# A change to a kernel

A Trainium2 kernel in raw Bass. Each change is traced through the code before it is run; then its result is given, and at the end why.

## The inputs

The reference program's inputs, by name, type and shape:

~~~text
x: float32 [1, 2048, 256]
ctx_1024: float32 [1, 1601, 256]
_lenS2: int32 [1]
L0_xattn_ln_g: float32 [256]
L0_xattn_ln_b: float32 [256]
L0_xattn_Wq: float32 [256, 1024]
L0_xattn_bq: float32 [1024]
L0_xattn_Wk: float32 [256, 1024]
L0_xattn_bk: float32 [1024]
L0_xattn_Wv: float32 [256, 1024]
L0_xattn_bv: float32 [1024]
L0_xattn_Wo: float32 [1024, 256]
L0_xattn_bo: float32 [256]
L0_ffn_gate_w: float32 [8, 256]
L0_ffn_w1: float32 [8, 512, 256]
L0_ffn_w2: float32 [8, 256, 512]
L0_ffn_w3: float32 [8, 512, 256]
~~~

## The kernel

This version passes the check below. Parts that the changes do not touch are left out, as marked.

~~~python
from contextlib import ExitStack
import concourse.bass as bass
from concourse import mybir
P = 128
F32 = mybir.dt.float32
BF16 = mybir.dt.bfloat16
I32 = mybir.dt.int32
U32 = mybir.dt.uint32
ALU = mybir.AluOpType
ACT = mybir.ActivationFunctionType
AX_X = mybir.AxisListType.X
S, D, H, HD = 2048, 256, 16, 64
L = 1601
E, FF = 8, 512
EPS = 1e-5
DT = D // P
KT = -(-L // P)
LP = KT * P
ST = S // P
PAIRS = H // 2
QC = 512
CH = S // QC
QT = QC // P
VW = 2 * HD + 1
BLOCKS = 2 * CH
LAG = 2
PRING = 4
QK_UNITS = 8
FT = FF // P
WC = 2 * DT * FF + FT * D
# ... lines 31 to 38 stand in the diff
        self.gsize = [2] * (kt // 2) + [1] * (kt % 2)
        self.groups = len(self.gsize)
# ... lines 41 to 62 left out
    def parts_of(self, s):
        i, m = divmod(s, self.groups)
        ahead, at = (2, m - self.groups + 2) if m >= self.groups - 2 else (1, m + 2)
# ... lines 66 to 80 left out
    def unit_block(self, u):
        kind, c = divmod(u, 4)
        n = (QC, self.kc)[kind]
        return kind, slice(c * n, (c + 1) * n), n
def for_key_count(engine, length, program):
    count = engine.value_load(length)
    def choose(plans):
        if len(plans) == 1:
            program(Plan(plans[0]))
            return
        with engine.If(count <= plans[0] * P):
            program(Plan(plans[0]))
        with engine.Else():
            choose(plans[1:])
    choose(KEY_TILES)
def need(eng, sem, index, per, count, least=0):
    if isinstance(index, int):
        if per * index + count > 0:
            eng.wait_ge(sem, per * index + count)
    else:
        assert per * least + count > 0
        eng.wait_ge(sem, index * per + count)
def hi_half(ap):
# ... lines 104 to 110 stand in the diff
        def maker(stack):
            def sb(name, shape, dt=F32):
                return stack.enter_context(nc.sbuf_tensor(name, shape, dt))
            def pb(name, shape, dt=F32):
                return stack.enter_context(nc.psum_tensor(name, shape, dt))
            return sb, pb
        sb, _ = maker(whole)
        cst = sb("cst", [P, 2 * P + KT + E + E * E + ST + MT])
        zeroed = sem("slots_zeroed")
        zeros = sb("zeros", [P, RW])
        ident_b = sb("ident_b", [P, P], BF16)
# ... lines 122 to 126 left out
        rank8 = cst[:, P + KT:P + KT + 8]
        with ExitStack() as upto_attend:
            sb, _ = maker(upto_attend)
            XH = sb("XH", [P, DT, S], BF16)
            XL = sb("XL", [P, DT, S], BF16)
            CHI = sb("CHI", [P, DT, LP], BF16)
            CLO = sb("CLO", [P, DT, LP], BF16)
# ... lines 134 to 146 left out
def prepare(nc, sem, maker, have):
    x, ctx_in, length, g, b = (have[k] for k in ("x", "ctx_in", "length", "g", "b"))
    rope, keypos, consts, cst = (have[k] for k in ("rope", "keypos", "consts", "cst"))
    zeros = have["zeros"]
# ... lines 151 to 154 left out
    XH, XL, CHI, CLO, ropeq, ropek, invalid, validc, ident_b, eps_col, ident = (have[k] for k in (
        "XH", "XL", "CHI", "CLO", "ropeq", "ropek", "invalid", "validc", "ident_b", "eps_col", "ident"))
    NT = KT + ST
    with ExitStack() as ctx:
        sb, pb = maker(ctx)
# ... lines 160 to 169 left out
        groups = [(r, t, min(t + GN, z)) for r, (a, z) in enumerate(rounds) for t in range(a, z, GN)]
# ... lines 171 to 210 left out
        with nc.Block() as block:
# ... lines 212 to 225 left out
            def _(act):
# ... lines 227 to 237 left out
                def scale(n):
                    hi, lo, d, t, k, at = turns[n]
# ... lines 240 to 243 left out
                def high(n):
                    hi, lo, d, t, k, at = turns[n]
# ... lines 246 to 374 left out
def attend(nc, sem, maker, have):
    XH, XL, CHI, CLO, ropeq, ropek, invalid, validc, ident_b = (have[k] for k in (
        "XH", "XL", "CHI", "CLO", "ropeq", "ropek", "invalid", "validc", "ident_b"))
# ... lines 378 to 382 left out
    x_slots, zeros, zeroed = (have[k] for k in ("x_slots", "zeros", "zeroed"))
    with ExitStack() as ctx:
        sb, pb = maker(ctx)
# ... lines 386 to 440 left out
        with nc.Block() as block:
# ... lines 442 to 640 left out
            def _(dve):
                def program(pl):
# ... lines 643 to 691 left out
                    def slot(p, s, last):
# ... lines 693 to 740 left out
            def _(pool):
                def program(pl):
# ... lines 743 to 745 left out
                    def sines(pair, u, least=0):
                        kind, cols, n = pl.unit_block(u)
# ... lines 748 to 750 left out
                    def sums(pair, u, least=0):
                        kind, cols, n = pl.unit_block(u)
# ... lines 753 to 756 left out
                    def qk_lo(pair, u, least=0):
                        kind, cols, n = pl.unit_block(u)
# ... lines 759 to 761 left out
                    def low(p, s):
                        g = pl.gsize[s % pl.groups]
                        need(pool, exp_done, p, BLOCKS * pl.kt, pl.tiles_of(s)[-1][0] + 1 + 2)
                        pool.tensor_tensor(prob_lo[:, s % PRING, 0:g, :], prob[:, s % PRING, 0:g, :],
                                           hi_half(prob[:, s % PRING, 0:g, :])[:, :, 1::2], ALU.subtract).then_inc(lo_pool, 1)
# ... lines 767 to 773 left out
                    def output(p, i):
                        need(pool, rden_made, p, BLOCKS, i + 1)
                        need(pool, o_stored[i % 2], p, 16 * BLOCKS // 2, 16 * (i // 2 + 1))
                        pool.tensor_tensor(o_out[:, i % 2, :, :], o_raw[:, i % 2, :, 0:HD], rden[:, i % 2, :].unsqueeze(2).to_broadcast([P, QT, HD]),
                                           ALU.mult).then_inc(o_made, 1)
                    def slot(p, s, last):
# ... lines 780 to 793 left out
                    pool.sem_inc(o_made, 2)
# ... lines 795 to 809 left out
            def _(sp):
                def program(pl):
                    def swap(pair, u, least=0):
                        kind, cols, n = pl.unit_block(u)
# ... lines 814 to 818 left out
                    def load_q(pair, a):
                        need(sp, qk_lo_made, pair, QK_UNITS, 4, 0 if isinstance(pair, int) else 1)
                        r = slice(a * HD, (a + 1) * HD)
# ... lines 822 to 824 left out
                    def load_k(pair, a):
                        need(sp, qk_lo_made, pair, QK_UNITS, 8, 0 if isinstance(pair, int) else 1)
                        n = pl.kt * P
                        r = slice(a * HD, (a + 1) * HD)
                        sp.dma_start(K1[a][0:HD, 0:n], next_hi[1][r, 0:n]).then_inc(k_loaded[a], 16)
                        sp.dma_start(K1[a][HD:P, 0:n], next_lo[1][r, 0:n]).then_inc(k_loaded[a], 16)
                        sp.dma_start(K2[a][0:HD, 0:n], next_hi[1][r, 0:n]).then_inc(k_loaded[a], 16)
# ... lines 832 to 841 stand in the diff
                        rows = o_dram[c * QC:(c + 1) * QC, :].rearrange("(t p) d -> p t d", p=P)
                        sp.dma_start(rows[:, :, bass.ds(p * P + a * HD, HD)], o_out[:, i % 2, :, :]).then_inc(o_stored[i % 2], 16)
                    def pair(p, last):
# ... lines 845 to 861 stand in the diff
                            load_q(p + 1, 1)
                            load_k(p + 1, 1)
                            load_v(p + 1, 1)
                    for i in range(2):
                        sp.sem_inc(o_stored[i], 16)
# ... lines 867 to 874 left out
                    for i in range(2):
                        sp.wait_ge(o_stored[i], 16 + 16 * PAIRS * BLOCKS // 2)
                for_key_count(sp, length, program)
def experts(nc, sem, maker, have):
    x, gate, w_exp, o_dram, out, wo_hi, wo_lo, bob = (have[k] for k in (
        "x", "gate", "w_exp", "o_dram", "out", "wo_hi", "wo_lo", "bob"))
    ident, ident_b, eps_col, rank8, cst, x_slots, zeroed = (have[k] for k in (
        "ident", "ident_b", "eps_col", "rank8", "cst", "x_slots", "zeroed"))
    with ExitStack() as both:
        sb, _ = maker(both)
        x1 = sb("x1", [P, ST, D])
        yrows = sb("yrows", [P, ST, RW])
# ... lines 887 to 900 stand in the diff
    J = H * HD // P
    with ExitStack() as ctx:
        sb, pb = maker(ctx)
# ... lines 904 to 916 left out
        wp = [pb(f"wp{i}", [P, 512]) for i in range(2)]
        yt = pb("yt", [P, 4, P])
        gp = pb("gp", [P, 512])
        o_loaded = [sem("o_loaded0"), sem("o_loaded1")]
        x_in_loaded = [sem(f"x_in_loaded{c}") for c in range(CH)]
# ... lines 922 to 924 left out
        wp_ready, x1_made, st_made, mv_made, sd_made, rs_made, nm_made = (sem(n) for n in (
            "wp_ready", "x1_made", "st_made", "mv_made", "sd_made", "rs_made", "nm_made"))
        yt_ready, yf_made, y_hi_made, y_lo_made, gp_ready, gp_read = (sem(n) for n in (
# ... lines 928 to 933 stand in the diff
        with nc.Block() as block:
            @block.sync
            def _(sp):
# ... lines 937 to 940 left out
                for c in range(CH):
                    sp.wait_ge(x1_made, QT * (c + 1))
                    sp.dma_start(out[0, c * QC:(c + 1) * QC, :].rearrange("(t p) d -> p t d", p=P),
                                 x1[:, c * QT:(c + 1) * QT, :]).then_inc(x1_stored, 16)
            @block.scalar
            def _(act):
                def load_x(c):
                    act.dma_start(x1[:, c * QT:(c + 1) * QT, :],
                                  x[0, c * QC:(c + 1) * QC, :].rearrange("(t p) d -> p t d", p=P)).then_inc(x_in_loaded[c], 16)
                load_x(0)
# ... lines 951 to 956 stand in the diff
                    t = step
# ... lines 958 to 962 left out
                    t = step - 2
# ... lines 964 to 966 left out
                    t = step - 4
                    if 0 <= t < ST:
# ... lines 969 to 972 left out
                        act.activation(yrows[:, t, 0:D].bitcast(BF16)[:, 0:D], normed[:, t % 2, :], ACT.Copy).then_inc(y_hi_made, 1)
                    n = step
                    if n < 2 * E:
                        act.wait_ge(we_loaded[n % WS], 16 * (n // WS + 1))
                        act.activation(half(we_hi, n), we32[:, n % WS, :], ACT.Copy).then_inc(we_hi_made, 1)
                        if n + 2 < 2 * E:
                            if n + 2 >= WS:
                                act.wait_ge(we_lo_made, n + 3 - WS)
# ... lines 981 to 988 stand in the diff
                        pool.wait_ge(we_hi_made, n + 1)
                        pool.tensor_tensor(half(we_lo, n), we32[:, n % WS, :], half(we_hi, n), ALU.subtract).then_inc(we_lo_made, 1)
                    t = step - 4
# ... lines 992 to 1001 stand in the diff
                        if t % QT == 0:
                            dve.wait_ge(x_in_loaded[t // QT], 16)
                        dve.tensor_tensor(x1[:, t, :], x1[:, t, :], bob[:], ALU.add).then_inc(bias_added, 1)
                        dve.wait_ge(bias_added, t + 1)
                        dve.wait_ge(wp_ready, t + 1)
                        dve.tensor_tensor(x1[:, t, :], wp[t % 2][:, 0:D], x1[:, t, :], ALU.add).then_inc(x1_made, 1)
                        dve.wait_ge(x1_made, t + 1)
                        dve.bn_stats(stats[:, t % 2, :], x1[:, t, :]).then_inc(st_made, 1)
                        dve.wait_ge(st_made, t + 1)
                        dve.bn_aggr(mv[:, t % 2, :], stats[:, t % 2, :]).then_inc(mv_made, 1)
                    t = step
                    if t < ST:
                        dve.wait_ge(oh_made, t + 1)
                        dve.tensor_tensor(OL[:, t % 2, :, :], ot[t % 2][:].rearrange("p b k c -> p (b k) c"), OH[:, t % 2, :, :],
                                          ALU.subtract).then_inc(ol_made, 1)
                    t = step - 3
                    if 0 <= t < ST:
                        dve.wait_ge(sd_made, t + 1)
                        dve.reciprocal(rstd[:, t % 2:t % 2 + 1], std[:, t % 2:t % 2 + 1]).then_inc(rs_made, 1)
                        dve.wait_ge(rs_made, t + 1)
                        if t >= 2:
                            dve.wait_ge(yt_ready, t - 1)
# ... lines 1024 to 1035 stand in the diff
                        pe.wait_ge(o_loaded[t % 2], 16 * (t // 2 + 1))
# ... lines 1037 to 1041 left out
                    t = step - 1
                    if 0 <= t < ST:
                        pe.wait_ge(ol_made, t + 1)
                        if t >= 2:
                            pe.wait_ge(x1_made, t - 1)
                        steps = [(z, w, j) for j in range(J) for z, w in ((OH, wo_hi), (OH, wo_lo), (OL, wo_hi))]
# ... lines 1048 to 1053 stand in the diff
                        if t >= 1:
# ... lines 1055 to 1058 left out
                    t = step - 5
                    if 0 <= t < ST:
                        pe.wait_ge(yf_made, t + 1)
                        if t == 0:
# ... lines 1063 to 1105 stand in the diff
        hid = sb("hid", [P, 2, FF])
        hid_lo = sb("hid_lo", [P, 2, FF], BF16)
        hT = sb("hT", [P, 2, 2, FT, P], BF16)
        y_out = sb("y_out", [P, TURN, D])
        p1 = pb("p1", [P, FF])
        p3 = pb("p3", [P, FF])
# ... lines 1112 to 1121 stand in the diff
        xt_ready, xt_made = sem("xt_ready"), sem("xt_made")
# ... lines 1123 to 1127 left out
        ht_hi_made, ht_lo_made = sem("ht_hi_made"), sem("ht_lo_made")
# ... lines 1129 to 1135 stand in the diff
        with nc.Block() as block:
            @block.sync
            def _(sp):
                def load(i, q=0):
                    if not isinstance(q, int) or i >= TURN:
                        need(sp, xt_ready, q, TURN, i - TURN + 1)
# ... lines 1142 to 1152 stand in the diff
                    load(i)
                body(turn, sp)
            @block.scalar
            def _(act):
# ... lines 1157 to 1160 left out
                def results(i, q=0):
# ... lines 1162 to 1166 left out
                    act.activation(y_out[:, i % TURN, :], py[i % 2][:, 0:D], ACT.Identity,
                                   scale=x_in[:, i % TURN, D + 1:D + 2]).then_inc(y_made, 1)
                def turn(q, tiles_, last):
                    for j in tiles_:
                        silu(j, q)
# ... lines 1172 to 1179 stand in the diff
            @block.gpsimd
            def _(pool):
                def store(i):
                    pool.wait_ge(x_tile[i % TURN], 16 * (i // TURN + 1))
                    pool.wait_ge(y_made, i + 1 + 2)
                    if i >= 1:
                        pool.wait_ge(y_stored[(i - 1) % TURN], 16 * ((i - 1) // TURN + 1))
# ... lines 1187 to 1275 stand in the diff
                def hidden(i, q=0):
                    need(dve, silu_made, q, TURN, i + 1)
                    need(dve, up3_ready, q, TURN, i + 1)
                    dve.tensor_tensor(hid[:, i % 2, :], act_s[:, i % 2, :], p3[:], ALU.mult).then_inc(hid_made, 1)
                def low(i, q=0):
                    need(dve, hid_made, q, TURN, i + 1 + 1)
                    dve.tensor_tensor(hid_lo[:, i % 2, :], hid[:, i % 2, :], hi_half(hid[:, i % 2, :])[:, 1::2],
                                      ALU.subtract).then_inc(hid_lo_made, 1)
# ... lines 1284 to 1287 left out
                def turn(q, tiles_, last):
                    for j in tiles_:
                        turn_low(j - 1, q)
                        hidden(j, q)
                        if not last or j + 1 < tiles_.stop:
                            turn_x(j + 1, q)
# ... lines 1294 to 1305 stand in the diff
                low(0)
                body(turn, dve)
                turn_low(MT - 1)
            @block.tensor
            def _(pe):
                def turn_x(i, q=0):
                    need(pe, x_tile[i % TURN], q, 16, 16 * (i // TURN + 1))
                    need(pe, xt_made, q, TURN, i)
                    for h in range(2):
                        for d in range(DT):
                            ins = pe.transpose(pxt[:, h, d, :], x_in[:, i % TURN, :].bitcast(BF16)[:, (h * DT + d) * P:(h * DT + d + 1) * P], ident_b[:])
                    ins.then_inc(xt_ready, 1)
                def up(expert, which, i, q=0):
# ... lines 1319 to 1324 left out
                    for n, (h, w, d) in enumerate(steps):
                        at = which * W3 + d * FF
# ... lines 1327 to 1339 left out
                def down(expert, i, q=0):
# ... lines 1341 to 1343 left out
                    for f in range(FT):
                        for n, (h, w) in enumerate(((0, we_hi), (0, we_lo), (1, we_hi))):
                            at = W2 + f * D
# ... lines 1347 to 1350 left out
                def turn(q, tiles_, last):
                    def owner_of(j):
                        return pe.value_load(owner[0:1, bass.ds(q * TURN + j, 1)], min_val=0, max_val=E - 1)
                    before, mine = owner_of(0), owner_of(1)
                    for j in tiles_:
                        up(mine, 0, j, q)
                        turn_hidden(j - 1, q)
                        up(mine, 1, j, q)
                        if not last or j + 1 < tiles_.stop:
                            turn_x(j + 1, q)
                        down(before, j - 1, q)
# ... lines 1362 to 1375 stand in the diff
                up(first, 0, 0)
# ... lines 1377 to 1379 left out
                turn_hidden(MT - 1)
                down(pe.value_load(owner[0:1, MT - 1:MT], min_val=0, max_val=E - 1), MT - 1)
# ... lines 1382 to 1424 left out
~~~

## The check

Each version is built for the chip and then run in the instruction-level simulator with its race detector on. The run must end, and the outputs must be finite and agree with the reference within bounds. A version can fail by a data race, a semaphore race, a deadlock, NaN or inf, wrong values, a read of memory that it has not written, or a refusal by the build. The simulator fills memory that was never written with NaN and refuses most reads of bytes that still belong to an earlier tile.

## Change 1, to the kernel above

~~~diff
--- before.py
+++ after.py
@@ -31,8 +31,9 @@
 MT = (2 * S + E * (P - 1)) // P
 KEY_TILES = (10, 11, 12, 13)
 RW = D + 2
-CLEAR_ROWS = -(-MT // (PAIRS - 1)) * P
-CLEAR_STEP = (MT * P - CLEAR_ROWS) // (PAIRS - 2)
+SLOT_ROWS = E * S + P
+CLEARS = SLOT_ROWS // P
+PAIR_CLEARS = -(-CLEARS // (PAIRS - 1))
 class Plan:
     def __init__(self, kt):
         self.kt = kt
@@ -104,7 +105,7 @@
     return ap.bitcast(BF16)
 def build(nc, x, ctx_in, length, g, b, w_pairs, b_pairs, bv_cols, wo, bo, gate, w_exp, rope, keypos, consts, out):
     o_dram = nc.dram_tensor("attention_out", [S, H * HD], F32, kind="Internal").ap()
-    x_slots = nc.dram_tensor("expert_inputs", [MT * P, RW], F32, kind="Internal").ap()
+    x_slots = nc.dram_tensor("expert_inputs", [SLOT_ROWS, RW], F32, kind="Internal").ap()
     with ExitStack() as whole:
         def sem(name):
             return whole.enter_context(nc.semaphore(name))
@@ -832,10 +833,10 @@
                     def load_v(pair, a):
                         need(sp, v_lo_made, pair, pl.v_units, pl.v_units, 0 if isinstance(pair, int) else 1)
                         sp.dma_start(VV[a][:, 0:pl.kt, :], next_v[:, a, 0:pl.kt, :]).then_inc(v_loaded[a], 16)
-                    def clear(p):
-                        some = bass.ds(p * CLEAR_STEP, CLEAR_ROWS)
-                        sp.dma_start(x_slots[some, :].rearrange("(t p) c -> p t c", p=P),
-                                     zeros[:].unsqueeze(1).to_broadcast([P, CLEAR_ROWS // P, RW])).then_inc(zeroed, 16)
+                    def clear(p, k):
+                        n = p * PAIR_CLEARS + k
+                        if k < PAIR_CLEARS and n < CLEARS:
+                            sp.dma_start(x_slots[n * P:(n + 1) * P, :], zeros[:]).then_inc(zeroed, 16)
                     def store(p, i):
                         a, c = set_of(i)
                         need(sp, o_made, p, BLOCKS, i + 1 + 2)
@@ -845,17 +846,19 @@
                         for s in range(LAG, BLOCKS * pl.groups + LAG):
                             if s % pl.groups == 1 and s > pl.groups:
                                 store(p, s // pl.groups - 1)
-                            if not last and s == pl.groups - 1:
-                                clear(p)
                             if last:
                                 continue
                             for u in range(QK_UNITS):
                                 if s == pl.hook_slot(u):
                                     swap(p + 1, u, 1)
+                                    clear(p, 2 * u)
+                                    clear(p, 2 * u + 1)
                             if s == pl.hook_slot(6) + 1:
                                 load_q(p + 1, 0)
                             if s == pl.hook_slot(9) + 1:
                                 load_k(p + 1, 0)
+                                for k in range(2 * QK_UNITS, PAIR_CLEARS):
+                                    clear(p, k)
                             if s == pl.hook_slot(12) + 1:
                                 load_v(p + 1, 0)
                         if not last:
@@ -887,14 +890,56 @@
         we_hi = sb("we_hi", [P, E, WC], BF16)
         we_lo = sb("we_lo", [P, E, WC], BF16)
         logits = sb("logits", [P, ST, E])
+        g8 = [sb(f"g8_{i}", [P, QT, E]) for i in range(3)]
+        pick = [sb(f"pick{i}", [P, QT, E]) for i in range(2)]
+        top = sb("top", [P, 4, QT])
+        ew = sb("ew", [P, 4, QT])
+        chosen = sb("chosen", [P, ST, E], BF16)
+        before_b = sb("before_b", [P, P], BF16)
+        ones_b = sb("ones_b", [P, P], BF16)
+        region = sb("region", [P, E])
+        count = sb("count", [P, E])
+        filled = sb("filled", [P, E, ST])
+        tiles = sb("tiles", [P, 4, E])
+        tri = sb("tri", [P, E, E])
+        slot_of = sb("slot_of", [P, QT, E])
+        slot_f = sb("slot_f", [P, 4, QT])
+        slot = sb("slot", [P, 2, ST], U32)
+        first_low = sb("first_low", [P, 2, QT])
+        ew_part = sb("ew_part", [P, 4, QT])
+        high_weight = sb("high_weight", [P, ST])
+        ended = sb("ended", [1, MT, E])
+        skipped = sb("skipped", [1, MT, E - 1])
+        owner_f = sb("owner_f", [1, 2, MT])
+        owner = sb("owner", [1, MT], I32)
+        scatter_f = sb("scatter_f", [1, 2, MT])
+        scatters = sb("scatters", [1, MT], I32)
+        row_f = sb("row_f", [1, 3, MT])
+        tile_row = sb("tile_row", [1, MT], I32)
         x1_stored = sem("x1_stored")
+        high_weighted, high_weights_set = sem("high_weighted"), sem("high_weights_set")
+        scattered_low, scattered_high = sem("scattered_low"), sem("scattered_high")
+        owner_made = sem("owner_made")
         project_out(nc, sem, maker, locals())
         mixture(nc, sem, maker, locals())
 def project_out(nc, sem, maker, have):
     x, gate, o_dram, ident, eps_col, x1, yrows, logits, cst, out, x1_stored = (have[k] for k in (
         "x", "gate", "o_dram", "ident", "eps_col", "x1", "yrows", "logits", "cst", "out", "x1_stored"))
-    at = 2 * P + KT + E + E * E
-    first_row, partition = cst[:, at:at + ST], cst[:, P:P + 1]
+    rank8, x_slots, zeroed = (have[k] for k in ("rank8", "x_slots", "zeroed"))
+    g8, pick, top, ew, chosen, before_b, ones_b, region, count, filled, tiles, tri = (have[k] for k in (
+        "g8", "pick", "top", "ew", "chosen", "before_b", "ones_b", "region", "count", "filled", "tiles", "tri"))
+    slot_of, slot_f, slot, first_low, ew_part, high_weight, ended, skipped, owner_f, owner = (have[k] for k in (
+        "slot_of", "slot_f", "slot", "first_low", "ew_part", "high_weight", "ended", "skipped", "owner_f", "owner"))
+    scatter_f, scatters, row_f, tile_row = (have[k] for k in ("scatter_f", "scatters", "row_f", "tile_row"))
+    high_weighted, high_weights_set, scattered_low, scattered_high, owner_made = (have[k] for k in (
+        "high_weighted", "high_weights_set", "scattered_low", "scattered_high", "owner_made"))
+    at = P + KT + E
+    rows_before = cst[:, at:at + P]
+    experts_before = cst[:, at + P:at + P + E * E]
+    multiples = cst[:, at + P + E * E:at + P + E * E + ST]
+    tile_numbers = cst[:, at + P + E * E + ST:at + P + E * E + ST + MT]
+    first_row, partition = multiples, cst[:, P:P + 1]
+    row_weights = yrows[:, :, D + 1]
     w_exp, we_hi, we_lo = (have[k] for k in ("w_exp", "we_hi", "we_lo"))
     HALF = WC // 2
     wo_hi, wo_lo, bob = (have[k] for k in ("wo_hi", "wo_lo", "bob"))
@@ -928,6 +973,12 @@
             "yt_ready", "yf_made", "y_hi_made", "y_lo_made", "gp_ready", "gp_read"))
         we_loaded = [sem(f"we_loaded{i}") for i in range(WS)]
         we_hi_made, we_lo_made = sem("we_hi_made"), sem("we_lo_made")
+        routed, picked, exp_made, chosen_made, pc_ready, pc_read, counted, slots_made, low_weighted = (sem(n) for n in (
+            "routed", "picked", "exp_made", "chosen_made", "pc_ready", "pc_read", "counted", "slots_made", "low_weighted"))
+        pc = gp[:, E:E + ST * E]
+        counts = wp[0][:, 0:E]
+        def batch(c):
+            return slice(c * QT, (c + 1) * QT)
         def half(w, n):
             return w[:, n // 2, (n % 2) * HALF:(n % 2 + 1) * HALF]
         STEPS = ST + 5
@@ -951,6 +1002,9 @@
                 act.dma_start(gate_sb[:], gate).then_inc(gate_loaded, 16)
                 def load_half(n):
                     act.dma_start(we32[:, n % WS, :], w_exp[n // 2, :, (n % 2) * HALF:(n % 2 + 1) * HALF]).then_inc(we_loaded[n % WS], 16)
+                def exponential(c):
+                    act.wait_ge(routed, c + 1)
+                    act.activation(ew[:, 0, :], top[:, 2, :], ACT.Exp).then_inc(exp_made, 1)
                 load_half(0)
                 load_half(1)
                 for step in range(STEPS):
@@ -981,8 +1035,28 @@
                             load_half(n + 2)
                     if step % QT == 0 and step // QT + 1 < CH:
                         load_x(step // QT + 1)
+                    if step >= 2 * QT + 1 and (step - 1) % QT == 0:
+                        exponential((step - 1) // QT - 2)
+                exponential(CH - 1)
             @block.gpsimd
             def _(pool):
+                def scatter_low(c):
+                    if c == 0:
+                        pool.wait_ge(zeroed, 16 * CLEARS)
+                    pool.wait_ge(slots_made, c + 1)
+                    pool.wait_ge(low_weighted, c + 1)
+                    pool.wait_ge(y_lo_made, QT * (c + 1))
+                    for t in range(c * QT, (c + 1) * QT):
+                        pool.indirect_dma_start(x_slots, bass.IndirectOffsetOnAxis(slot[:, 0, t:t + 1], 0),
+                                                yrows[:, t, :], None).then_inc(scattered_low, 16)
+                def scatter_high(c):
+                    pool.wait_ge(scattered_low, 16 * QT * (c + 1))
+                    pool.wait_ge(high_weighted, c + 1)
+                    pool.tensor_copy(row_weights[:, batch(c)], high_weight[:, batch(c)]).then_inc(high_weights_set, 1)
+                    pool.wait_ge(high_weights_set, c + 1)
+                    for t in range(c * QT, (c + 1) * QT):
+                        pool.indirect_dma_start(x_slots, bass.IndirectOffsetOnAxis(slot[:, 1, t:t + 1], 0),
+                                                yrows[:, t, :], None).then_inc(scattered_high, 16)
                 for step in range(STEPS):
                     n = step
                     if n < 2 * E:
@@ -992,10 +1066,90 @@
                     if 0 <= t < ST:
                         pool.wait_ge(y_hi_made, t + 1)
                         pool.tensor_tensor(yrows[:, t, 0:D].bitcast(BF16)[:, D:2 * D], normed[:, t % 2, :], yrows[:, t, 0:D].bitcast(BF16)[:, 0:D], ALU.subtract).then_inc(y_lo_made, 1)
+                    if step >= 2 * QT + 2 and step % QT == 2:
+                        scatter_low(step // QT - 2)
+                    if step >= 3 * QT and step % QT == 0:
+                        scatter_high(step // QT - 3)
+                scatter_low(CH - 1)
             @block.vector
             def _(dve):
+                chain = [0]
+                def then(ins):
+                    chain[0] += 1
+                    ins.then_inc(picked, 1)
+                    dve.wait_ge(picked, chain[0])
+                def choose(c):
+                    ranks = rank8.unsqueeze(1).to_broadcast([P, QT, E])
+                    left = logits[:, batch(c), :]
+                    dve.wait_ge(gp_read, QT * (c + 1))
+                    for k in range(2):
+                        def wide(row):
+                            return top[:, row, :].unsqueeze(2).to_broadcast([P, QT, E])
+                        then(dve.tensor_reduce(top[:, k, :], left, AX_X, ALU.max))
+                        then(dve.tensor_tensor(g8[0][:], left, wide(k), ALU.is_ge))
+                        then(dve.tensor_tensor(g8[1][:], g8[0][:], ranks, ALU.mult))
+                        then(dve.tensor_reduce(top[:, 3, :], g8[1][:], AX_X, ALU.max))
+                        then(dve.tensor_tensor(pick[k][:], g8[1][:], wide(3), ALU.is_equal))
+                        if k == 0:
+                            then(dve.scalar_tensor_tensor(out=g8[2][:], in0=pick[0][:], scalar=-3e38, in1=left,
+                                                          op0=ALU.mult, op1=ALU.add))
+                            left = g8[2][:]
+                    dve.tensor_tensor(chosen[:, batch(c), :], pick[0][:], pick[1][:], ALU.add).then_inc(chosen_made, 1)
+                    dve.tensor_tensor(top[:, 2, :], top[:, 1, :], top[:, 0, :], ALU.subtract).then_inc(routed, 1)
+                def place(c):
+                    dve.wait_ge(pc_ready, c + 1)
+                    dve.tensor_tensor(slot_of[:], pc[:, c * QT * E:(c + 1) * QT * E].rearrange("p (t e) -> p t e", e=E),
+                                      region[:].unsqueeze(1).to_broadcast([P, QT, E]), ALU.add).then_inc(pc_read, 1)
+                    dve.wait_ge(pc_read, c + 1)
+                    for k in range(2):
+                        then(dve.tensor_tensor(g8[k][:], slot_of[:], pick[k][:], ALU.mult))
+                        then(dve.tensor_reduce(slot_f[:, k, :], g8[k][:], AX_X, ALU.add))
+                    then(dve.tensor_tensor(slot_f[:, 2, :], slot_f[:, 0, :], slot_f[:, 1, :], ALU.min))
+                    then(dve.tensor_tensor(slot_f[:, 3, :], slot_f[:, 0, :], slot_f[:, 1, :], ALU.max))
+                    dve.tensor_copy(slot[:, :, batch(c)], slot_f[:, 2:4, :]).then_inc(slots_made, 1)
+                def weights(c):
+                    dve.wait_ge(exp_made, c + 1)
+                    then(dve.tensor_scalar(ew[:, 1, :], ew[:, 0, :], 1.0, None, ALU.add))
+                    then(dve.reciprocal(ew[:, 2, :], ew[:, 1, :]))
+                    then(dve.tensor_tensor(ew[:, 3, :], ew[:, 0, :], ew[:, 2, :], ALU.mult))
+                    then(dve.tensor_tensor(first_low[:, 0, :], slot_f[:, 0, :], slot_f[:, 1, :], ALU.is_lt))
+                    then(dve.tensor_tensor(first_low[:, 1, :], slot_f[:, 0, :], slot_f[:, 1, :], ALU.is_gt))
+                    for k, (into, done) in enumerate(((row_weights[:, batch(c)], low_weighted), (high_weight[:, batch(c)], high_weighted))):
+                        for m in range(2):
+                            then(dve.tensor_tensor(ew_part[:, 2 * k + m, :], ew[:, 2 + m, :], first_low[:, (k + m) % 2, :], ALU.mult))
+                        dve.tensor_tensor(into, ew_part[:, 2 * k, :], ew_part[:, 2 * k + 1, :], ALU.add).then_inc(done, 1)
+                    dve.wait_ge(high_weighted, c + 1)
+                def owners():
+                    dve.wait_ge(counted, 1)
+                    then(dve.tensor_copy(count[:], counts))
+                    then(dve.tensor_tensor(filled[:], count[:].unsqueeze(2).to_broadcast([P, E, ST]),
+                                           multiples.unsqueeze(1).to_broadcast([P, E, ST]), ALU.is_gt))
+                    then(dve.tensor_reduce(tiles[:, 0, :], filled[:], AX_X, ALU.add))
+                    then(dve.tensor_tensor(tri[:], tiles[:, 0, :].unsqueeze(1).to_broadcast([P, E, E]),
+                                           experts_before.rearrange("p (a b) -> p a b", b=E), ALU.mult))
+                    then(dve.tensor_reduce(tiles[:, 1, :], tri[:], AX_X, ALU.add))
+                    then(dve.tensor_tensor(tiles[:, 2, :], tiles[:, 1, :], tiles[:, 0, :], ALU.add))
+                    then(dve.tensor_scalar(tiles[:, 3, :], tiles[:, 0, :], -float(P), float(S), ALU.mult, ALU.add))
+                    then(dve.tensor_tensor(ended[:], tile_numbers[0:1, :].unsqueeze(2).to_broadcast([1, MT, E]),
+                                           tiles[0:1, 2, :].unsqueeze(1).to_broadcast([1, MT, E]), ALU.is_ge))
+                    then(dve.tensor_reduce(owner_f[:, 0, :], ended[:], AX_X, ALU.add))
+                    then(dve.tensor_scalar(owner_f[:, 1, :], owner_f[:, 0, :], float(E - 1), None, ALU.min))
+                    then(dve.tensor_copy(owner[:], owner_f[:, 1, :]))
+                    then(dve.tensor_tensor(skipped[:], ended[:, :, 0:E - 1],
+                                           tiles[0:1, 3, 0:E - 1].unsqueeze(1).to_broadcast([1, MT, E - 1]), ALU.mult))
+                    then(dve.tensor_reduce(row_f[:, 0, :], skipped[:], AX_X, ALU.add))
+                    then(dve.scalar_tensor_tensor(out=row_f[:, 1, :], in0=tile_numbers[0:1, :], scalar=float(P), in1=row_f[:, 0, :],
+                                                  op0=ALU.mult, op1=ALU.add))
+                    then(dve.tensor_scalar(row_f[:, 2, :], row_f[:, 1, :], float(E * S), None, ALU.min))
+                    then(dve.tensor_copy(tile_row[:], row_f[:, 2, :]))
+                    then(dve.tensor_scalar(scatter_f[:, 0, :], tile_numbers[0:1, :], tiles[0:1, 2, 0:1], None, ALU.is_ge))
+                    then(dve.tensor_scalar(scatter_f[:, 1, :], scatter_f[:, 0, :], 1.0, None, ALU.add))
+                    dve.tensor_copy(scatters[:], scatter_f[:, 1, :]).then_inc(owner_made, 1)
                 ids = yrows[:].bitcast(I32)
                 dve.tensor_scalar(ids[:, :, D], first_row, partition, None, ALU.add)
+                dve.tensor_copy(before_b[:], rows_before)
+                dve.memset(ones_b[:], 1.0)
+                dve.tensor_scalar(region[:], rank8, -float(S), float(E * S), ALU.mult, ALU.add)
                 for step in range(STEPS):
                     t = step - 2
                     if 0 <= t < ST:
@@ -1024,12 +1178,32 @@
                             dve.wait_ge(y_lo_made, t - 1)
                         dve.tensor_scalar(normed[:, t % 2, :], x1[:, t, :], mv[:, t % 2, 0:1], rstd[:, t % 2:t % 2 + 1],
                                           ALU.subtract, ALU.mult).then_inc(nm_made, 1)
+                    if step >= 2 * QT + 1 and (step - 1) % QT == 0:
+                        place((step - 1) // QT - 2)
+                    if step >= 2 * QT + 2 and (step - 2) % QT == 0:
+                        weights((step - 2) // QT - 2)
                     t = step - 5
                     if 0 <= t < ST:
                         dve.wait_ge(gp_ready, t + 1)
                         dve.tensor_copy(logits[:, t, :], gp[:, 0:E]).then_inc(gp_read, 1)
+                    if step >= 2 * QT and step % QT == 0:
+                        choose(step // QT - 2)
+                place(CH - 1)
+                weights(CH - 1)
+                owners()
             @block.tensor
             def _(pe):
+                def places(c):
+                    pe.wait_ge(chosen_made, c + 1)
+                    mine = pc[:, c * QT * E:(c + 1) * QT * E]
+                    pe.matmul(mine, before_b[:], chosen[:, batch(c), :].rearrange("p t e -> p (t e)"), start=True, stop=False)
+                    for t in range(c * QT):
+                        pe.matmul(mine, ones_b[:], chosen[:, t:t + 1, :].to_broadcast([P, QT, E]), start=False, stop=False)
+                    for t in range(c * QT, (c + 1) * QT - 1):
+                        ins = pe.matmul(mine[:, (t + 1 - c * QT) * E:QT * E], ones_b[:],
+                                        chosen[:, t:t + 1, :].to_broadcast([P, (c + 1) * QT - 1 - t, E]),
+                                        start=False, stop=t == (c + 1) * QT - 2)
+                    ins.then_inc(pc_ready, 1)
                 for step in range(STEPS):
                     t = step
                     if t < ST:
@@ -1048,6 +1222,8 @@
                         for n, (z, w, j) in enumerate(steps):
                             ins = pe.matmul(wp[t % 2][:, 0:D], z[:, t % 2, j, :], w[:, j, :], start=n == 0, stop=n == len(steps) - 1)
                         ins.then_inc(wp_ready, 1)
+                    if step >= 2 * QT + 1 and (step - 1) % QT == 0:
+                        places((step - 1) // QT - 2)
                     t = step - 4
                     if 0 <= t < ST:
                         pe.wait_ge(nm_made, t + 1)
@@ -1063,43 +1239,26 @@
                             pe.wait_ge(gate_loaded, 16)
                         else:
                             pe.wait_ge(gp_read, t)
+                        if t >= QT and t % QT == 0:
+                            pe.wait_ge(pc_read, t // QT)
                         for d in range(DT):
                             ins = pe.matmul(gp[:, 0:E], YF[:, t % 2, d, :], gate_sb[:, d, :], start=d == 0, stop=d == DT - 1)
                         ins.then_inc(gp_ready, 1)
+                places(CH - 1)
+                pe.wait_ge(x1_made, ST - 1)
+                for t in range(ST):
+                    ins = pe.matmul(counts, ones_b[:], chosen[:, t, :], start=t == 0, stop=t == ST - 1)
+                ins.then_inc(counted, 1)
 def mixture(nc, sem, maker, have):
-    out, x1, yrows, we_hi, we_lo, logits = (have[k] for k in ("out", "x1", "yrows", "we_hi", "we_lo", "logits"))
-    cst, rank8, ident_b, x_slots, zeroed, x1_stored = (have[k] for k in ("cst", "rank8", "ident_b", "x_slots", "zeroed", "x1_stored"))
-    at = P + KT + E
-    rows_before = cst[:, at:at + P]
-    experts_before = cst[:, at + P:at + P + E * E]
-    multiples = cst[:, at + P + E * E:at + P + E * E + ST]
-    tile_numbers = cst[:, at + P + E * E + ST:at + P + E * E + ST + MT]
+    out, yrows, we_hi, we_lo = (have[k] for k in ("out", "yrows", "we_hi", "we_lo"))
+    ident_b, x_slots, x1_stored = (have[k] for k in ("ident_b", "x_slots", "x1_stored"))
+    slot, high_weight, owner, scatters, tile_row = (have[k] for k in ("slot", "high_weight", "owner", "scatters", "tile_row"))
+    high_weighted, high_weights_set, scattered_low, scattered_high, owner_made = (have[k] for k in (
+        "high_weighted", "high_weights_set", "scattered_low", "scattered_high", "owner_made"))
     W3, W2 = DT * FF, 2 * DT * FF
     TURN = 6
     with ExitStack() as ctx:
         sb, pb = maker(ctx)
-        g8 = [sb(f"g8_{i}", [P, ST, E]) for i in range(3)]
-        pick = [sb(f"pick{i}", [P, ST, E]) for i in range(2)]
-        top = sb("top", [P, 4, ST])
-        ew = sb("ew", [P, 4, ST])
-        chosen = sb("chosen", [P, ST, E], BF16)
-        before_b = sb("before_b", [P, P], BF16)
-        ones_b = sb("ones_b", [P, P], BF16)
-        count = sb("count", [P, E])
-        filled = sb("filled", [P, E, ST])
-        tiles = sb("tiles", [P, 4, E])
-        tri = sb("tri", [P, E, E])
-        slot_of = sb("slot_of", [P, ST, E])
-        slot_f = sb("slot_f", [P, 4, ST])
-        slot = sb("slot", [P, 2, ST], U32)
-        first_low = sb("first_low", [P, 2, ST])
-        ew_part = sb("ew_part", [P, 4, ST])
-        high_weight = sb("high_weight", [P, ST])
-        ended = sb("ended", [1, MT, E])
-        owner_f = sb("owner_f", [1, 2, MT])
-        owner = sb("owner", [1, MT], I32)
-        scatter_f = sb("scatter_f", [1, 2, MT])
-        scatters = sb("scatters", [1, MT], I32)
         x_in = sb("x_in", [P, TURN, RW])
         xT = sb("xT", [P, 2, 2, DT, P], BF16)
         act_s = sb("act_s", [P, 2, FF])
@@ -1112,10 +1271,6 @@
         pxt = pb("pxt", [P, 2, DT, P], BF16)
         pht = [pb(f"pht{i}", [P, 2, FT, P], BF16) for i in range(2)]
         py = [pb(f"py{i}", [P, 512]) for i in range(2)]
-        pc = pb("pc", [P, 512])
-        routed, picked, exp_made, chosen_made, counted, slots_made, low_weighted, high_weighted, owner_made = (sem(n) for n in (
-            "routed", "picked", "exp_made", "chosen_made", "counted", "slots_made", "low_weighted", "high_weighted", "owner_made"))
-        scattered_low, scattered_high = sem("scattered_low"), sem("scattered_high")
         rows_placed = sem("rows_placed")
         load_turn = sem("load_turn")
         x_tile = [sem(f"x_tile{i}") for i in range(TURN)]
@@ -1129,7 +1284,6 @@
         down_ready = sem("down_ready")
         y_made = sem("y_made")
         y_stored = [sem(f"y_stored{i}") for i in range(TURN)]
-        high_weights_set = sem("high_weights_set")
         row_weights = yrows[:, :, D + 1]
         def body(program, engine):
             program(0, range(1, MT), True)
@@ -1142,11 +1296,13 @@
                         sp.wait_ge(y_stored[i % TURN], 16 * (i // TURN))
                     sp.sem_inc(load_turn, 1)
                     sp.wait_ge(rows_placed, sp.value_load(scatters[0:1, bass.ds(q * TURN + i, 1)], min_val=1, max_val=2))
-                    sp.dma_start(x_in[:, i % TURN, :], x_slots[bass.ds((q * TURN + i) * P, P), :]).then_inc(x_tile[i % TURN], 16)
+                    row = sp.value_load(tile_row[0:1, bass.ds(q * TURN + i, 1)], min_val=0, max_val=E * S)
+                    sp.dma_start(x_in[:, i % TURN, :], x_slots[bass.ds(row, P), :]).then_inc(x_tile[i % TURN], 16)
                 def turn(q, tiles_, last):
                     for j in tiles_:
                         if not last or j + TURN < tiles_.stop:
                             load(j + TURN, q)
+                sp.sem_inc(rows_placed, 1)
                 sp.wait_ge(owner_made, 1)
                 sp.wait_ge(scattered_low, 16 * ST)
                 for i in range(TURN + 1):
@@ -1172,8 +1328,6 @@
                         results(j - 1, q)
                 act.sem_inc(y_made, 2)
                 act.sem_inc(ht_hi_made, 1)
-                act.wait_ge(routed, 1)
-                act.activation(ew[:, 0, :], top[:, 2, :], ACT.Exp).then_inc(exp_made, 1)
                 silu(0)
                 body(turn, act)
                 results(MT - 1)
@@ -1187,89 +1341,22 @@
                     ids = x_in[:, i % TURN, :].bitcast(I32)[:, D:D + 1]
                     pool.indirect_dma_start(out[0], bass.IndirectOffsetOnAxis(ids, 0), y_out[:, i % TURN, :], None,
                                             bounds_check=S - 1, oob_is_err=False, compute_op=ALU.add).then_inc(y_stored[i % TURN], 16)
-                pool.sem_inc(rows_placed, 1)
-                pool.wait_ge(zeroed, 16 * (PAIRS - 1))
-                pool.wait_ge(slots_made, 1)
-                pool.wait_ge(low_weighted, 1)
-                for k in range(2):
-                    if k == 1:
-                        pool.wait_ge(scattered_low, 16 * ST)
-                        pool.wait_ge(high_weighted, 1)
-                        pool.tensor_copy(row_weights, high_weight[:]).then_inc(high_weights_set, 1)
-                        pool.wait_ge(high_weights_set, 1)
-                    for t in range(ST):
-                        pool.indirect_dma_start(x_slots, bass.IndirectOffsetOnAxis(slot[:, k, t:t + 1], 0),
-                                                yrows[:, t, :], None).then_inc((scattered_low, scattered_high)[k], 16)
+                last = slice((CH - 1) * QT, ST)
+                pool.wait_ge(scattered_low, 16 * ST)
+                pool.wait_ge(high_weighted, CH)
+                pool.tensor_copy(row_weights[:, last], high_weight[:, last]).then_inc(high_weights_set, 1)
+                pool.wait_ge(high_weights_set, CH)
+                for t in range((CH - 1) * QT, ST):
+                    pool.indirect_dma_start(x_slots, bass.IndirectOffsetOnAxis(slot[:, 1, t:t + 1], 0),
+                                            yrows[:, t, :], None).then_inc(scattered_high, 16)
                 pool.wait_ge(scattered_high, 16 * ST)
                 pool.sem_inc(rows_placed, 1)
-                pool.wait_ge(scattered_low, 16 * ST)
                 pool.wait_ge(x1_stored, 16 * CH)
                 for i in range(MT):
                     store(i)
                 pool.wait_ge(y_stored[(MT - 1) % TURN], 16 * ((MT - 1) // TURN + 1))
             @block.vector
             def _(dve):
-                chain = [0]
-                def then(ins):
-                    chain[0] += 1
-                    ins.then_inc(picked, 1)
-                    dve.wait_ge(picked, chain[0])
-                def choose():
-                    ranks = rank8.unsqueeze(1).to_broadcast([P, ST, E])
-                    left = logits
-                    for k in range(2):
-                        def wide(row):
-                            return top[:, row, :].unsqueeze(2).to_broadcast([P, ST, E])
-                        then(dve.tensor_reduce(top[:, k, :], left[:], AX_X, ALU.max))
-                        then(dve.tensor_tensor(g8[0][:], left[:], wide(k), ALU.is_ge))
-                        then(dve.tensor_tensor(g8[1][:], g8[0][:], ranks, ALU.mult))
-                        then(dve.tensor_reduce(top[:, 3, :], g8[1][:], AX_X, ALU.max))
-                        then(dve.tensor_tensor(pick[k][:], g8[1][:], wide(3), ALU.is_equal))
-                        if k == 0:
-                            then(dve.scalar_tensor_tensor(out=g8[2][:], in0=pick[0][:], scalar=-3e38, in1=logits[:],
-                                                          op0=ALU.mult, op1=ALU.add))
-                            left = g8[2]
-                    dve.tensor_tensor(chosen[:], pick[0][:], pick[1][:], ALU.add).then_inc(chosen_made, 1)
-                    dve.tensor_tensor(top[:, 2, :], top[:, 1, :], top[:, 0, :], ALU.subtract).then_inc(routed, 1)
-                def place():
-                    dve.wait_ge(counted, 1)
-                    then(dve.tensor_copy(count[:], py[0][:, 0:E]))
-                    then(dve.tensor_tensor(filled[:], count[:].unsqueeze(2).to_broadcast([P, E, ST]),
-                                           multiples.unsqueeze(1).to_broadcast([P, E, ST]), ALU.is_gt))
-                    then(dve.tensor_reduce(tiles[:, 0, :], filled[:], AX_X, ALU.add))
-                    then(dve.tensor_tensor(tri[:], tiles[:, 0, :].unsqueeze(1).to_broadcast([P, E, E]),
-                                           experts_before.rearrange("p (a b) -> p a b", b=E), ALU.mult))
-                    then(dve.tensor_reduce(tiles[:, 1, :], tri[:], AX_X, ALU.add))
-                    then(dve.tensor_scalar(tiles[:, 3, :], tiles[:, 1, :], float(P), None, ALU.mult))
-                    then(dve.tensor_tensor(slot_of[:], pc[:, 0:ST * E].rearrange("p (t e) -> p t e", e=E),
-                                           tiles[:, 3, :].unsqueeze(1).to_broadcast([P, ST, E]), ALU.add))
-                    for k in range(2):
-                        then(dve.tensor_tensor(g8[k][:], slot_of[:], pick[k][:], ALU.mult))
-                        then(dve.tensor_reduce(slot_f[:, k, :], g8[k][:], AX_X, ALU.add))
-                    then(dve.tensor_tensor(slot_f[:, 2, :], slot_f[:, 0, :], slot_f[:, 1, :], ALU.min))
-                    then(dve.tensor_tensor(slot_f[:, 3, :], slot_f[:, 0, :], slot_f[:, 1, :], ALU.max))
-                    dve.tensor_copy(slot[:], slot_f[:, 2:4, :]).then_inc(slots_made, 1)
-                def owners():
-                    then(dve.tensor_tensor(tiles[:, 2, :], tiles[:, 1, :], tiles[:, 0, :], ALU.add))
-                    then(dve.tensor_tensor(ended[:], tile_numbers[0:1, :].unsqueeze(2).to_broadcast([1, MT, E]),
-                                           tiles[0:1, 2, :].unsqueeze(1).to_broadcast([1, MT, E]), ALU.is_ge))
-                    then(dve.tensor_reduce(owner_f[:, 0, :], ended[:], AX_X, ALU.add))
-                    then(dve.tensor_scalar(owner_f[:, 1, :], owner_f[:, 0, :], float(E - 1), None, ALU.min))
-                    then(dve.tensor_copy(owner[:], owner_f[:, 1, :]))
-                    then(dve.tensor_scalar(scatter_f[:, 0, :], tile_numbers[0:1, :], tiles[0:1, 2, 0:1], None, ALU.is_ge))
-                    then(dve.tensor_scalar(scatter_f[:, 1, :], scatter_f[:, 0, :], 1.0, None, ALU.add))
-                    dve.tensor_copy(scatters[:], scatter_f[:, 1, :]).then_inc(owner_made, 1)
-                def weights():
-                    dve.wait_ge(exp_made, 1)
-                    then(dve.tensor_scalar(ew[:, 1, :], ew[:, 0, :], 1.0, None, ALU.add))
-                    then(dve.reciprocal(ew[:, 2, :], ew[:, 1, :]))
-                    then(dve.tensor_tensor(ew[:, 3, :], ew[:, 0, :], ew[:, 2, :], ALU.mult))
-                    then(dve.tensor_tensor(first_low[:, 0, :], slot_f[:, 0, :], slot_f[:, 1, :], ALU.is_lt))
-                    then(dve.tensor_tensor(first_low[:, 1, :], slot_f[:, 0, :], slot_f[:, 1, :], ALU.is_gt))
-                    for k, (into, done) in enumerate(((row_weights, low_weighted), (high_weight[:], high_weighted))):
-                        for m in range(2):
-                            then(dve.tensor_tensor(ew_part[:, 2 * k + m, :], ew[:, 2 + m, :], first_low[:, (k + m) % 2, :], ALU.mult))
-                        dve.tensor_tensor(into, ew_part[:, 2 * k, :], ew_part[:, 2 * k + 1, :], ALU.add).then_inc(done, 1)
                 def turn_x(i, q=0):
                     need(dve, xt_ready, q, TURN, i + 1)
                     dve.tensor_copy(xT[:, i % 2, :, :, :], pxt[:]).then_inc(xt_made, 1)
@@ -1294,12 +1381,6 @@
                         low(j, q)
                 dve.sem_inc(hid_made, 1)
                 dve.sem_inc(ht_lo_made, 1)
-                dve.tensor_copy(before_b[:], rows_before)
-                dve.memset(ones_b[:], 1.0)
-                choose()
-                place()
-                weights()
-                owners()
                 turn_x(0)
                 hidden(0)
                 turn_x(1)
@@ -1362,14 +1443,6 @@
                         if j + 1 < tiles_.stop:
                             before, mine = mine, owner_of(j + 1)
                 pe.sem_inc(down_ready, 2)
-                pe.wait_ge(chosen_made, 1)
-                pe.matmul(pc[:, 0:ST * E], before_b[:], chosen[:].rearrange("p t e -> p (t e)"), start=True, stop=False)
-                for t in range(ST - 1):
-                    pe.matmul(pc[:, (t + 1) * E:ST * E], ones_b[:], chosen[:, t:t + 1, :].to_broadcast([P, ST - 1 - t, E]),
-                              start=False, stop=t == ST - 2)
-                for t in range(ST):
-                    ins = pe.matmul(py[0][:, 0:E], ones_b[:], chosen[:, t, :], start=t == 0, stop=t == ST - 1)
-                ins.then_inc(counted, 1)
                 pe.wait_ge(owner_made, 1)
                 first = pe.value_load(owner[0:1, 0:1], min_val=0, max_val=E - 1)
                 turn_x(0)
~~~

### Trace

1. The diff in order.
   - Constants: `SLOT_ROWS = E * S + P` = 16512, `CLEARS` = 129, `PAIR_CLEARS` = 19.
   - `x_slots` grows to 16512 rows.
   - `clear(p, k)` issues one 128-row DMA, called beside `swap` and `load_k`.
   - Routing buffers move to `experts`. `region`, `skipped`, `row_f` and `tile_row` are new.
   - `project_out` gains `pc` (in `gp`), `counts` (in `wp[0]`) and semaphores `pc_ready` and `pc_read`.
   - ACT gains `exponential`. Pool gains `scatter_low` and `scatter_high`. DVE gains `choose`, `place`, `weights` and `owners`. PE gains `places` and the counts.
   - `mixture` loses these. SP there reads `tile_row` and issues `sp.sem_inc(rows_placed, 1)`, while Pool keeps only the later increment.

2. Clears. `k` = 0..15 come from `2 * u`, `2 * u + 1`, and 16..18 from the `load_k` slot. For p = 0, n = 0..18; for p = 3, n = 57..75; for p = 6, n = 114..128, the rest cut by `n < CLEARS`. The total is 129 DMAs, or 2064, and `pool.wait_ge(zeroed, 16 * CLEARS)` is the full sum. This needs `p` to be a Python integer. The calls of `pair` are left out, so that is not decided here.

3. Bank `gp`. `pc` is columns 8..135 and logits are columns 0..7 of one bank. Could PE write `pc` while DVE reads logits? `choose(0)` runs at DVE step 8 after `dve.wait_ge(gp_read, 4)`, and `places(0)` at PE step 9 waits `chosen_made` 1, so the read of t = 3 has ended. The next gate matmul, t = 4 in the same step, waits `pc_read` 1. t = 8 waits 2 and t = 12 waits 3. `places(3)` follows all gate matmuls and waits `chosen_made` 4, behind `gp_read` 16. Every bank access is ordered.

4. Accumulation bits. The Trainium skill's PSUM page says a first matmul clears bits of the whole bank, not data. `places(c)` opens on all 32 of its columns, and its followers run back to back on PE, so no gate start falls inside the group. For c = 1 it adds tiles 0..3 everywhere, then tiles 4, 5, 6 to later columns. Those are the right prefix counts. A later gate start leaves the data, and `pc` is already read.

5. `counts` on `wp[0]`. The last projection there is t = 14, and `pe.wait_ge(x1_made, 15)` closes its read. t = 15 uses `wp[1]`, another bank.

6. Deadlock question around step 9. DVE `place(0)` waits on PE `places(0)`, which needs DVE step 8. DVE step 9 before it needs `wp_ready` 8 (PE step 8), `sd_made` 7 (ACT step 8) and `y_lo_made` 5 (Pool step 8). `weights(0)` at DVE step 10 needs ACT's `exponential(0)` at step 9, which needs `routed` 1 from DVE step 8. Pool's `scatter_low(0)` at step 10 needs `low_weighted` 1, and DVE before it needs `y_lo_made` 6 from Pool step 9. At the end, `choose(3)` at step 20 precedes `places(3)`, `place(3)`, `exponential(3)` and `weights(3)`. No cycle appears.

7. Reuse of small buffers. `pick` from `choose(c)` is used in `place(c)` (steps 8, 9) before `choose(1)` at 12. ACT's read of `top[:, 2, :]` is covered by `exp_made` in `weights(c)` before that overwrite. `slot_f` is rewritten only after `weights(c)`. `region`, `before_b` and `ones_b` are written at the start of DVE's stream, with many completion waits before the first use.

8. Scatters. The low ones issue at steps 10, 14, 18 and after the loop, the high ones at 12, 16, 20 and in `mixture`. At step 12 only four low DMAs exist, so `scattered_low` 64 is an exact full sum. At 16 it is 128, at 20 it is 192, and in `mixture` 256. The overwrite of `row_weights` therefore follows the reads. The DMA page's warning about two DMAs sharing a count does not bite.

9. Values. With ranks E − e, `region[e]` = e·S. `row_f` gives tile·128 plus the sum over ended experts of (S − 128·tiles), which is e·S plus the tile offset. The cap at 16384 gives the zero rows 16384..16511, inside 16512. All values are exact in fp32. The constants of `cst` start at the same offset: P + KT + E + P + E·E equals 2P + KT + E + E·E. Expert 0 receives only low slots, so count 1 still suits its tiles.

10. Space. `x1` 16384, `yrows` 16512, the expert weights 98304, `logits` 512 and about 6.9 KB of moved buffers leave tens of KiB for the projection buffers under the 208 KiB limit of the SBUF page. Their declarations are left out, and growth is small.

11. Semaphore `rows_placed`. Both increments used to be Pool's. Now SP runs `sp.sem_inc(rows_placed, 1)` and Pool runs `pool.sem_inc(rows_placed, 1)` after `scattered_high`. Does anything order them? In this block Pool waits on `scattered_low`, `high_weighted`, `high_weights_set` and `scattered_high`, none of which SP increments here. Thus 0→1 may come from SP or from Pool. SP then waits for 1 or 2 by `scatters`. By arithmetic the wait is sound, as SP's own increment precedes it. By tracking, value 1 can belong to either engine, and a wait for 1 can be met by different increments. The other printed seeds (`o_made`, `o_stored`, `y_made`, `ht_hi_made`, `hid_made`, `ht_lo_made`, `down_ready`) are raised by the engine that issues the later increments. This one breaks that arrangement, and no line closes it.

12. Weighing. Data ordering, banks, counts and row arithmetic close. Two points stay open: whether `p` is an integer, and the unordered increments of `rows_placed` from two engines. The second is visible on the printed lines and exists on every schedule. The forecast is a semaphore race there. If the detector accepts SP's program order as enough, the version passes, with the shared `gp` bank as its riskiest access, closed by `pe.wait_ge(pc_read, t // QT)`.

Verdict before the run: it fails with a semaphore race (chance of passing: 45 in 100).

### Result

The version passed the check.

## Why change 1 passed

A near version failed with a data race:

~~~text
PsumBankConflict: PSUM bank conflict (core 0): DVE READ(gp) and the earlier PE WRITE(gp) both use PSUM bank 7, partitions 0-31, and nothing orders them: the earlier instruction is PE instruction #11546 and engine DVE is only synchronized with PE instructions through #11530.
Prior Instruction I-89284 :  PE Matmult out=[dt.float32@gp_set+136:[[512, 128], [1, 8]]] in=[dt.bfloat16@chosen_set+120:[[128, 128], [1, 8]], dt.bfloat16@ones_b_set:[[128, 128], [1, 128]]] start_tensor_calc=False stop_tensor_calc=True tile_size=(128, 128) tile_position=(0, 0)  update:S[counted]++1
[cut]
~~~

From that version to this one:

~~~diff
--- before.py
+++ after.py
@@ -977,5 +977,5 @@
             "routed", "picked", "exp_made", "chosen_made", "pc_ready", "pc_read", "counted", "slots_made", "low_weighted"))
         pc = gp[:, E:E + ST * E]
-        counts = gp[:, E + ST * E:2 * E + ST * E]
+        counts = wp[0][:, 0:E]
         def batch(c):
             return slice(c * QT, (c + 1) * QT)
@@ -1246,4 +1246,5 @@
                         ins.then_inc(gp_ready, 1)
                 places(CH - 1)
+                pe.wait_ge(x1_made, ST - 1)
                 for t in range(ST):
                     ins = pe.matmul(counts, ones_b[:], chosen[:, t, :], start=t == 0, stop=t == ST - 1)
~~~

The place that could most easily have broken is the expert count after `places(CH - 1)`. DVE's `place(3)` waits `pc_ready` 4, then reads `pc` in `gp`. PE goes straight on to the `counts` matmuls, and no printed line makes them wait for that read.

The passing version sets `counts = wp[0][:, 0:E]`, another bank, so the two may overlap. `pe.wait_ge(x1_made, ST - 1)` waits for 15, the increment of DVE's add that read `wp[0]` for t = 14. The add for t = 15 reads `wp[1]`. `owners()` reads the counts only after `dve.wait_ge(counted, 1)`.

The near version put the counts in columns 136 to 143 of `gp`. The message names `gp_set+136` in the matmul that updates `counted`, and places DVE's knowledge of PE at #11530 against #11546. The gap of 16 is the ST count matmuls, so #11530 is the matmul that raises `pc_ready` to 4, and the DVE read is the `pc` read of `place(3)`. The columns are disjoint but the bank is shared.

The deciding rule is in the message: two engines on one PSUM bank and partitions need an order. The Trainium skill's PSUM page agrees, since disjoint columns still collide.

On a chip. No chip run of this version is shown, and a pass in the simulator leaves that open.

The trace in hindsight. The forecast was wrong. Step 11 went wrong at "a wait for 1 can be met by different increments". It noted that SP's own increment precedes the wait, and still took two incrementing engines to make a race. `sp.sem_inc(rows_placed, 1)` stands on SP before every `sp.wait_ge(rows_placed, ...)`, so a wait for 1 is met already by SP's own increment and asks nothing of Pool. A wait for 2 is the full sum of the two increments, so it cannot pass without Pool's, which follows `pool.wait_ge(scattered_high, 16 * ST)`. The step said "By arithmetic the wait is sound" and should have ended there. The passing version has this pattern, and the check accepts it.

Step 5 named the right wait and the other bank. Step 3's "Every bank access is ordered" holds for `gp` in this version, because the tail matmuls write `wp[0]`; neither it nor step 12, which named `pc_read` as the closing line, set those matmuls beside `place(CH - 1)`. That wait stands before gate matmuls t = 4, 8 and 12 and closes the reads of the first three batches; after the last batch the choice of bank protects the read.

To carry over. When a change packs several results into one PSUM bank, check what PE writes after the last batch against the other engine's last read of that bank, because waits inside the loop do not cover the tail. When two engines raise one semaphore, check whether each wait is met by the waiter's own earlier `sem_inc` or by the full sum.
